# A change to a kernel

A Trainium2 kernel in Tile for eight cores. Each change is traced through the code before it is run; then its result is given, and at the end why.

## The inputs

From the reference program:

~~~python
kernel_name = 'mk_conv_attn_hybrid_d2_conv_nhwc768_r4_fec9df'
~~~

The reference program's inputs, by name, type and shape, before any split over the cores:

~~~text
x: bfloat16 [4, 16, 16, 192]
L0_conv_gate_w: bfloat16 [8, 192]
L0_conv_fc1_w: bfloat16 [8, 512, 192]
L0_conv_fc1_b: bfloat16 [8, 512]
L0_conv_fc2_w: bfloat16 [8, 192, 512]
L0_conv_fc2_b: bfloat16 [8, 192]
L0_conv_w1_w: bfloat16 [512, 192]
L0_conv_w1_b: bfloat16 [512]
L0_conv_w3_w: bfloat16 [512, 192]
L0_conv_w3_b: bfloat16 [512]
L0_conv_w2_w: bfloat16 [192, 512]
L0_conv_w2_b: bfloat16 [192]
L1_attn_w_qkv: bfloat16 [576, 192]
L1_attn_w_out: bfloat16 [192, 192]
L1_attn_b_out: bfloat16 [192]
L1_ffn_w_gate: bfloat16 [192, 16]
L1_ffn_expert_bias: bfloat16 [16]
L1_ffn_wg: bfloat16 [16, 192, 384]
L1_ffn_wu: bfloat16 [16, 192, 384]
L1_ffn_wd: bfloat16 [16, 384, 192]
L1_ffn_swg: bfloat16 [192, 384]
L1_ffn_swu: bfloat16 [192, 384]
L1_ffn_swd: bfloat16 [384, 192]
~~~

## The kernel

This version passes the check below.

~~~python
import numpy as np
import ml_dtypes
from concourse import mybir
import concourse.bass as bass
from concourse.libnrt import PhysicalAddress
from concourse.masks import make_identity
from concourse.replica_groups import get_dma_mask_from_physical, logical_to_physical_core_id
F32 = mybir.dt.float32
BF = mybir.dt.bfloat16
HF = mybir.dt.float16
ACT = mybir.ActivationFunctionType
ALU = mybir.AluOpType
AX = mybir.AxisListType
PE_POOL = mybir.EngineType.Pool
GROUPS = [list(range(8))]
LN2_A, LN2_B = 1.1142578125, 0.6220703125
def input_shard_spec():
    b = ("core_a", "core_b")
    return {
        "x": (b, None, None, None),
        "L0_conv_fc1_w": ("hbm", None, None),
        "L0_conv_fc1_b": ("hbm", None),
        "L0_conv_fc2_w": ("hbm", None, None),
        "L0_conv_fc2_b": ("hbm", None),
        "L0_conv_w1_w": ("hbm", None),
        "L0_conv_w1_b": ("hbm",),
        "L0_conv_w3_w": ("hbm", None),
        "L0_conv_w3_b": ("hbm",),
        "L0_conv_w2_w": (None, "hbm"),
    }
PLAN = (
    "e1 m2 D0 f04 e2 m3 D1 e3 m4 D2 x0 T0 f33 e4 m5 x1 T1 D3 e5 f32 D4 x2 T2 C0 D5 v0 f42 x3 T3 c1 c2 x4 T4 P0 P1 P2 c3 x5 c4 P3 P4 n0"
    " T5 f03 c5 P5 f12 n1"
)
def pair_matrices():
    m = np.zeros((64, 2, 128), np.float32)
    for p in range(64):
        for q in range(128):
            if p // 2 == (q % 64) // 2:
                m[p, 0, q] = 0.5
                m[p, 1, q] = 0.5 if p % 2 == 0 else -0.5
    return m
def kernel(tc, ins, outs):
    nc = tc.nc
    same = (np.arange(128)[:, None] % 32) == (np.arange(128)[None, :] % 32)
    mask_np = np.concatenate([same * 1.0, same * -LN2_B], 1).astype(np.float16)
    pm_dram = nc.inline_tensor(pair_matrices().reshape(64, 256))
    mask_dram = nc.inline_tensor(mask_np)
    with tc.sbuf_pool(name="sb", bufs=1) as sb, tc.sbuf_pool(name="rot", bufs=3) as rot:
        rcv = sb.tile([128, 2, 2, 192], F32, name="rcv")
        oall = sb.tile([128, 8, 192], BF, name="oall")
        warm = sb.tile([128, 512], BF, name="warm")
        nc.vector.memset(warm[:], 0.0)
        nc.vector.memset(oall[:], 0.0)
        with tc.collective(
            replica_groups=GROUPS, shared_outs=[rcv[:], oall[:]], sems=2
        ) as cc:
            with tc.manual_schedule():
                body(tc, nc, cc, sb, rot, ins, outs, rcv, oall, pm_dram, mask_dram, warm)
def body(tc, nc, cc, sb, rot, ins, outs, rcv, oall, pm_dram, mask_dram, warm):
    V, S, T, G = nc.vector, nc.scalar, nc.tensor, nc.gpsimd
    x16 = sb.tile([128, 2, 192], BF, name="x16")
    nc.sync.dma_start(
        out=x16[:], in_=ins["x"].rearrange("o h w c -> (o h w) c").rearrange("(p j) c -> p j c", j=2)
    )
    w13 = sb.tile([128, 2, 2, 192], BF, name="w13")
    S.dma_start(out=w13[:, 0], in_=ins["L0_conv_w1_w"].rearrange("(p i) c -> p i c", i=2))
    S.dma_start(out=w13[:, 1], in_=ins["L0_conv_w3_w"].rearrange("(p i) c -> p i c", i=2))
    pm = sb.tile([64, 2, 128], F32, name="pm")
    nc.sync.dma_start(out=pm[:], in_=pm_dram[:, :].rearrange("p (a b) -> p a b", a=2))
    w2a = sb.tile([128, 256], BF, name="w2a")
    w2b = sb.tile([64, 256], BF, name="w2b")
    S.dma_start(out=w2a[:], in_=ins["L0_conv_w2_w"][0:128, :])
    S.dma_start(out=w2b[:], in_=ins["L0_conv_w2_w"][128:192, :])
    S.preload_act_table(ACT.Gelu)
    wf1 = sb.tile([128, 4, 4, 192], BF, name="wf1")
    wf2a = sb.tile([128, 4, 512], BF, name="wf2a")
    wf2b = sb.tile([128, 2, 512], BF, name="wf2b")
    b1 = sb.tile([128, 4, 4], BF, name="b1")
    f1w, f2w = ins["L0_conv_fc1_w"], ins["L0_conv_fc2_w"]
    for pr in range(2):
        es = slice(2 * pr, 2 * pr + 2)
        for e in (2 * pr, 2 * pr + 1):
            nc.sync.dma_start(out=wf1[:, e], in_=f1w[e].rearrange("(p i) c -> p i c", i=4))
        nc.sync.dma_start(out=wf2a[:, es], in_=f2w[es, 0:128, :].rearrange("e c i -> c e i"))
        for a in range(2):
            nc.sync.dma_start(out=wf2b[64 * a : 64 * a + 64, pr], in_=f2w[2 * pr + a, 128:192, :])
    ident = sb.tile([128, 128], BF, name="ident")
    make_identity(nc, ident[:])
    mhalf = sb.tile([128, 1], F32, name="mhalf")
    G.memset(mhalf[:], -0.5)
    epst = sb.tile([128, 1], F32, name="epst")
    G.memset(epst[:], 1e-5)
    waug = sb.tile([128, 2, 5], HF, name="waug")
    G.memset(waug[:], 0.5)
    pid = G.partition_id()
    gw = sb.tile([8, 192], BF, name="gw")
    G.dma_start(out=gw[0:4], in_=ins["L0_conv_gate_w"][bass.ds((pid % 2) * 4, 4), :])
    G.dma_start(out=gw[4:8], in_=ins["L0_conv_gate_w"][bass.ds(4 - (pid % 2) * 4, 4), :])
    b13 = sb.tile([128, 2, 2], BF, name="b13")
    G.dma_start(out=b13[:, 0], in_=ins["L0_conv_w1_b"].rearrange("(p i) -> p i", i=2))
    G.dma_start(out=b13[:, 1], in_=ins["L0_conv_w3_b"].rearrange("(p i) -> p i", i=2))
    identh = sb.tile([128, 128], HF, name="identh")
    V.tensor_copy(out=identh[:], in_=ident[:])
    identl = sb.tile([128, 128], HF, name="identl")
    V.tensor_scalar(out=identl[:], in0=ident[:], scalar1=LN2_A, scalar2=None, op0=ALU.mult)
    def tr2(out, lo, hi=None, ident=ident):
        hi = lo if hi is None else hi
        p = lo.shape[0]
        T.transpose(out[0:64], lo, ident[0:p, 0:p])
        T.transpose(out[64:128], hi, ident[0:p, 0:p])
    z = sb.tile([128, 2, 192], F32, name="z")
    wqkT = sb.tile([128, 3, 2, 8, 32], BF, name="wqkT")
    vv = sb.tile([128, 2, 12, 17], HF, name="vv")
    wvT = sb.tile([128, 3, 96], BF, name="wvT")
    woT = sb.tile([96, 2, 192], BF, name="woT")
    with tc.psum_pool(name="psA", bufs=2) as pa:
        def dummies(n, ps):
            for _ in range(n):
                T.matmul(ps[:, 0:512], lhsT=warm[:, 0:128], rhs=warm[:], start=True, stop=True)
        dps = pa.tile([128, 512], F32, name="dps", tag="o")
        dummies(5, dps)
        gps = pa.tile([128, 4], F32, name="gps", tag="o")
        xTl = pa.tile([64, 3, 256], BF, name="xTl", tag="fb")
        for k in range(3):
            for j in range(2):
                T.transpose(xTl[:, k, j * 128 : j * 128 + 128], x16[:, j, k::3], ident[:])
        xTp = pa.tile([128, 3, 256], BF, name="xTp", tag="fa")
        for k in range(3):
            for j in range(2):
                tr2(xTp[:, k, j * 128 : j * 128 + 128], x16[:, j, k::3])
        st6 = sb.tile([64, 2, 6], F32, name="st6")
        mv = sb.tile([64, 2], F32, name="mv")
        xflat = xTl[:].rearrange("p k t -> p (k t)")
        for h in range(2):
            V.bn_stats(out=st6[:, h, :], in_=xflat[:, 384 * h : 384 * h + 384])
        V.bn_aggr(out=mv[:], in_=st6[:].rearrange("p a b -> p (a b)"))
        def tr_batch(items):
            ps = pa.tile([128, 8, 128], BF, name="tps", tag="tp")
            for n, a in enumerate(items):
                if isinstance(a, tuple):
                    tr2(ps[:, n, :], *a)
                else:
                    T.transpose(ps[:, n, :], a, ident[:])
            return ps
        def pk(ap, k):
            return ap.rearrange("p a c -> p (a c)")[:, k::3]
        w13T = sb.tile([128, 2, 3, 128], BF, name="w13T")
        ps = tr_batch([pk(w13[:, g], k) for g in range(2) for k in range(3)])
        S.copy(out=w13T[:].rearrange("p g k c -> p (g k) c"), in_=ps[:, 0:6, :])
        T.matmul(gps[:, 1:2], lhsT=pm[:, 0, :], rhs=epst[0:64], start=True, stop=False, skip_group_check=True)
        T.matmul(gps[:, 0:2], lhsT=pm[:, 0, :], rhs=mv[:, 0:2], start=False, stop=True, skip_group_check=True)
        T.matmul(gps[:, 2:3], lhsT=pm[:, 1, :], rhs=mv[:, 0:1], start=False, stop=True, skip_group_check=True)
        gr = sb.tile([128, 1], F32, name="gr")
        gs = sb.tile([128, 3], F32, name="gs")
        V.tensor_copy(out=gs[:], in_=gps[:, 0:3])
        V.scalar_tensor_tensor(out=gr[:], in0=gs[:, 2:3], scalar=gs[:, 2:3], in1=gs[:, 1:2], op0=ALU.mult, op1=ALU.add)
        rs = sb.tile([128, 1], F32, name="rs")
        G.tensor_tensor(out=rs[:], in0=gr[:], in1=mhalf[:], op=ALU.pow)
        G.dma_start(out=b1[:], in_=ins["L0_conv_fc1_b"].rearrange("e (p i) -> p e i", i=4))
        bb = sb.tile([5, 192], BF, name="bb")
        G.dma_start(out=bb[0:4], in_=ins["L0_conv_fc2_b"][:, :])
        G.dma_start(out=bb[4:5], in_=ins["L0_conv_w2_b"][:].unsqueeze(0))
        maskt = sb.tile([128, 256], HF, name="maskt")
        G.dma_start(out=maskt[:], in_=mask_dram[:, :])
        bo = sb.tile([128, 192], BF, name="bo")
        G.dma_start(out=bo[:], in_=ins["L1_attn_b_out"][:].partition_broadcast(128))
        wgt = sb.tile([64, 3, 16], BF, name="wgt")
        G.dma_start(out=wgt[:], in_=ins["L1_ffn_w_gate"].rearrange("(p k) e -> p k e", k=3))
        eb = sb.tile([128, 16], BF, name="eb")
        G.dma_start(out=eb[:], in_=ins["L1_ffn_expert_bias"][:].partition_broadcast(128))
        G.memset(wqkT[:], 0.0)
        G.memset(vv[:, :, :, 16:17], 1.0)
        f1T = sb.tile([128, 4, 6, 128], BF, name="f1T")
        f2T = sb.tile([128, 4, 4, 192], BF, name="f2T")
        def ev(eng, out, in_):
            if eng is S:
                S.copy(out=out, in_=in_)
            else:
                V.tensor_copy(out=out, in_=in_)
        def prep1(x, e):
            ps = tr_batch([pk(wf1[:, x, 2 * i : 2 * i + 2], k) for i in range(2) for k in range(3)])
            ev(e, f1T[:, x], ps[:, 0:6])
        def prep3(pr, e):
            es = slice(2 * pr, 2 * pr + 2)
            ps = tr_batch([wf2b[:, pr, ic::4] for ic in range(4)])
            ev(e, f2T[:, es, :, 128:192], ps[:, 0:4, :].rearrange("p i (e c) -> p e i c", e=2))
        def prep4(pr, e):
            es = slice(2 * pr, 2 * pr + 2)
            ps = tr_batch([wf2a[:, e_, ic::4] for e_ in (2 * pr, 2 * pr + 1) for ic in range(4)])
            ev(e, f2T[:, es, :, 0:128], ps[:].rearrange("p (e i) c -> p e i c", e=2))
        prep1(0, S)
        w2T = sb.tile([128, 2, 192], BF, name="w2T")
        gwT = sb.tile([64, 3, 8], BF, name="gwT")
        ps = pa.tile([128, 512], BF, name="tps2", tag="o")
        for ic in range(2):
            T.transpose(ps[:, 192 * ic : 192 * ic + 128], w2a[:, ic::2], ident[:])
            T.transpose(ps[:, 192 * ic + 128 : 192 * ic + 192], w2b[:, ic::2], ident[0:64, 0:64])
        prep1(1, S)
        for k in range(3):
            T.transpose(ps[0:64, 384 + 8 * k : 392 + 8 * k], gw[:, k::3], ident[0:8, 0:8])
        dps = pa.tile([128, 512], F32, name="dps2", tag="fb")
        dummies(5, dps)
        xnT = sb.tile([128, 3, 256], HF, name="xnT")
        for k in range(3):
            V.tensor_scalar(
                out=xnT[:, k, :], in0=xTp[:, k, :], scalar1=gs[:, 0:1], scalar2=rs[:],
                op0=ALU.subtract, op1=ALU.mult,
            )
        V.tensor_copy(out=gwT[:].rearrange("p a c -> p (a c)"), in_=ps[0:64, 384:408])
        V.tensor_copy(out=w2T[:].rearrange("p a c -> p (a c)"), in_=ps[:, 0:384])
        hs = sb.tile([128, 2, 256], HF, name="hs")
        pgu = [pa.tile([128, 2, 256], F32, name=f"pgu{a}", tag="f" + "ab"[a]) for a in range(2)]
        for g in range(2):
            for k in range(3):
                for a in range(2):
                    T.matmul(pgu[a][:, g], lhsT=w13T[64 * a : 64 * a + 64, g, k], rhs=xnT[64 * a : 64 * a + 64, k],
                             start=(k == 0), stop=(k == 2))
        lgp = pa.tile([128, 2, 8], F32, name="lgp", tag="o")
        for j in range(2):
            for k in range(3):
                T.matmul(
                    lgp[:, j, :], lhsT=xnT[0:64, k, j * 128 : j * 128 + 128], rhs=gwT[:, k, :],
                    start=(k == 0), stop=(k == 2),
                )
        gg = sb.tile([128, 2, 256], HF, name="gg")
        for ic in range(2):
            S.activation(out=gg[:, ic], in_=pgu[ic][:, 0], func=ACT.Gelu, bias=b13[:, 0, ic : ic + 1])
        hh = [sb.tile([128, 4, 256], HF, name=f"hh{e}") for e in range(4)]
        def fc1(e):
            pp = [pa.tile([128, 2, 256], F32, name=f"pf{a}", tag="f" + "ab"[a]) for a in range(2)]
            for i in range(2):
                for k in range(3):
                    for a in range(2):
                        T.matmul(
                            pp[a][:, i], lhsT=f1T[64 * a : 64 * a + 64, e, i * 3 + k],
                            rhs=xnT[64 * a : 64 * a + 64, k], start=(k == 0), stop=(k == 2),
                        )
            return pp
        def gelu(e, pp):
            for i in range(2):
                for a in range(2):
                    ic = 2 * i + a
                    S.activation(out=hh[e][:, ic], in_=pp[a][:, i], func=ACT.Gelu, bias=b1[:, e, ic : ic + 1])
        w8 = sb.tile([128, 2, 8], F32, name="w8")
        pos = {}
        def fc2(e, acc=True):
            po = pos[e] = pa.tile([128, 2, 192], F32, name="po", tag="o")
            for j in range(2):
                for ic in range(4):
                    T.matmul(po[:, j], lhsT=hh[e][:, ic, j * 128 : j * 128 + 128], rhs=f2T[:, e, ic],
                             start=(ic == 0), stop=(ic == 3))
            if acc:
                fc2_acc(e)
        def fc2_acc(e):
            po = pos.pop(e)
            for j in range(2):
                V.scalar_tensor_tensor(
                    out=z[:, j], in0=po[:, j], scalar=w8[:, j, e : e + 1], in1=z[:, j],
                    op0=ALU.mult, op1=ALU.add,
                )
        lg = sb.tile([128, 2, 8], F32, name="lg")
        V.tensor_copy(out=lg[:], in_=lgp[:])
        pp0 = fc1(0)
        m8 = sb.tile([128, 2, 8], F32, name="m8")
        nm = sb.tile([128, 2], F32, name="nm")
        th = sb.tile([128, 2, 8], F32, name="th")
        ge = sb.tile([128, 2, 8], F32, name="ge")
        for j in range(2):
            V.max(out=m8[:, j, :], in_=lg[:, j, :])
        for j in range(2):
            V.tensor_scalar(out=nm[:, j : j + 1], in0=m8[:, j, 0:1], scalar1=m8[:, j, 1:2], scalar2=-0.5,
                            op0=ALU.add, op1=ALU.mult)
        for j in range(2):
            V.tensor_scalar(out=ge[:, j], in0=lg[:, j], scalar1=m8[:, j, 1:2], scalar2=0.5,
                            op0=ALU.is_ge, op1=ALU.mult)
        for ic in range(2):
            V.scalar_tensor_tensor(
                out=hs[:, ic], in0=pgu[ic][:, 1], scalar=b13[:, 1, ic : ic + 1], in1=gg[:, ic],
                op0=ALU.add, op1=ALU.mult,
            )
        gelu(0, pp0)
        for j in range(2):
            S.activation(out=th[:, j, :], in_=lg[:, j, :], func=ACT.Tanh, bias=nm[:, j : j + 1], scale=1.0)
        prep3(0, V)
        prep4(0, V)
        pp1 = fc1(1)
        gelu(1, pp1)
        for j in range(2):
            V.scalar_tensor_tensor(out=w8[:, j], in0=th[:, j], scalar=1.0, in1=ge[:, j], op0=ALU.add, op1=ALU.mult)
        V.tensor_copy(out=waug[:, :, 0:4], in_=w8[:, :, 0:4])
        prep1(2, V)
        po = pa.tile([128, 2, 192], F32, name="po", tag="o")
        for j in range(2):
            for ic in range(2):
                T.matmul(po[:, j], lhsT=hs[:, ic, j * 128 : j * 128 + 128], rhs=w2T[:, ic],
                         start=(ic == 0 and j == 0), stop=False, skip_group_check=True)
        prep1(3, V)
        pp2 = fc1(2)
        gelu(2, pp2)
        wTp = pa.tile([5, 2, 128], HF, name="wTp", tag="tp")
        for j in range(2):
            T.transpose(wTp[:, j, :], waug[:, j, :], identh[:])
        wT = sb.tile([5, 2, 128], HF, name="wT")
        V.tensor_copy(out=wT[:], in_=wTp[:])
        fc2(0, False)
        for j in range(2):
            T.matmul(po[:, j], lhsT=wT[:, j, :], rhs=bb[:], start=False, stop=True, skip_group_check=True)
        V.scalar_tensor_tensor(out=z[:], in0=x16[:], scalar=0.5, in1=po[:], op0=ALU.mult, op1=ALU.add)
        fc2_acc(0)
        pp3 = fc1(3)
        gelu(3, pp3)
        prep3(1, V)
        prep4(1, V)
        fc2(1)
        fc2(2)
        fc2(3)
        wqk_n = sb.tile([96, 2, 2, 192], BF, name="wqk_n")
        wv_n = sb.tile([96, 2, 192], BF, name="wv_n")
        wo_n = sb.tile([96, 2, 192], BF, name="wo_n")
        wqkv = ins["L1_attn_w_qkv"]
        nc.sync.dma_start(out=wqk_n[:], in_=wqkv[0:384, :].rearrange("(m b r) c -> r m b c", m=2, b=2))
        nc.sync.dma_start(out=wv_n[:], in_=wqkv[384:576, :].rearrange("(b r) c -> r b c", b=2))
        nc.sync.dma_start(out=wo_n[:], in_=ins["L1_attn_w_out"].rearrange("(b r) c -> r b c", b=2))
        NE = 17
        wgu = sb.tile([128, NE, 3, 384], BF, name="wgu")
        wd = sb.tile([128, NE, 3, 192], BF, name="wd")
        nc.sync.dma_start(out=wgu[0:64, 16], in_=ins["L1_ffn_swg"].rearrange("(p k) i -> p k i", k=3))
        nc.sync.dma_start(out=wgu[64:128, 16], in_=ins["L1_ffn_swu"].rearrange("(p k) i -> p k i", k=3))
        nc.sync.dma_start(out=wd[:, 16], in_=ins["L1_ffn_swd"].rearrange("(p k) c -> p k c", k=3))
        for e in range(0, 16, 4):
            if e == 4:
                late = []
            for o in range(2):
                es = slice(e + o, e + o + 3, 2)
                h0, h1 = slice(0, 64), slice(64, 128)
                hg, hu = (h0, h1) if o == 0 else (h1, h0)
                d = nc.sync.dma_start(out=wgu[hg, es], in_=ins["L1_ffn_wg"][es].rearrange("e (p k) i -> p e k i", k=3))
                if e == 4 and o == 0:
                    late.append(d)
                nc.sync.dma_start(out=wgu[hu, es], in_=ins["L1_ffn_wu"][es].rearrange("e (p k) i -> p e k i", k=3))
            es = slice(e, e + 4)
            nc.sync.dma_start(out=wd[:, es], in_=ins["L1_ffn_wd"][es].rearrange("e (p k) c -> p e k c", k=3))
        id96 = ident[0:96, 0:96]
        ps = pa.tile([128, 6, 96], BF, name="tpq", tag="tp")
        for m in range(2):
            for k in range(3):
                T.transpose(ps[:, m * 3 + k, :], pk(wqk_n[:, m], k), id96)
        for m in range(2):
            S.activation(
                out=wqkT[:, :, m, 0:6, 0:16],
                in_=ps[:, 3 * m : 3 * m + 3, :].rearrange("p k (h d) -> p k h d", h=6),
                func=ACT.Copy, scale=(0.25, 1.0)[m],
            )
        ps = pa.tile([128, 3, 96], BF, name="tpv", tag="tp")
        for k in range(3):
            T.transpose(ps[:, k], pk(wv_n[:], k), id96)
        S.copy(out=wvT[:], in_=ps[:])
        ps = pa.tile([96, 2, 192], BF, name="tpo", tag="tp")
        for b in range(2):
            for c in range(2):
                T.transpose(ps[:, c, b * 96 : b * 96 + 96], wo_n[:, b, c * 96 : c * 96 + 96], id96)
        S.copy(out=woT[:], in_=ps[:])
        S.preload_act_table_set("natural_log_exp_and_others")
        dps = pa.tile([128, 512], F32, name="dps", tag="o")
        dummies(8, dps)
    for arm in tc.SwitchCoreId([PE_POOL], n=128):
        j = arm.logical % 2
        me, peer = arm.pa.pnc, arm.pa.pnc ^ 1
        tr = []
        for n, (dst, core) in enumerate([(1, peer), (1, peer), (0, me), (0, me)]):
            slot = n % 2
            dj = j if core == me else 1 - j
            tile_ = dj if slot == 0 else 1 - dj
            tr.append(
                bass.RemoteDMATransfer(
                    dma_engine_mask=0xF << (4 * n),
                    srcs=[z[:, tile_, :]],
                    dsts=[bass.Dst(rcv[:, dst, slot, :], rid=arm.pa.rid, pnc=core, write_sem=cc.sems[0].sem)],
                    alu_op=bass.HOSTGEN_ALU_COPY,
                )
            )
        cc.remote_dma_fused(tr)
    cc.wait_inc(cc.sems[0], 16, acquire=[rcv[:]])
    with tc.psum_pool(name="psB", bufs=1) as pb:
        SC = {}
        zz = [pb.tile([128, 512], F32, name=f"z{a}") for a in range(2)]
        z0, z1 = zz[0][:], zz[1][:]
        t = [sb.tile([128, 192], F32, name=f"t{s}") for s in range(2)]
        xn = [sb.tile([128, 192], HF, name=f"xn{s}") for s in range(2)]
        st2 = sb.tile([128, 2, 6], F32, name="st2")
        mv2 = sb.tile([128, 2, 2], F32, name="mv2")
        lnv = sb.tile([128, 2], F32, name="lnv")
        rs2 = sb.tile([128, 2], F32, name="rs2")
        t0 = V.tensor_tensor(out=t[0][:], in0=rcv[:, 0, 0], in1=rcv[:, 1, 0], op=ALU.add)
        tc.add_manual_dep(
            late[0].ins, t0.ins.name,
            mybir.DependencyInfo(mybir.DependencyClass.Sync, mybir.DependencyReason.DATA),
            reason="bulk weight loads follow the pair exchange",
        )
        G.tensor_tensor(out=t[1][:], in0=rcv[:, 0, 1], in1=rcv[:, 1, 1], op=ALU.add)
        for s in range(2):
            V.bn_stats(out=st2[:, s, :], in_=t[s][:])
            V.bn_aggr(out=mv2[:, s, :], in_=st2[:, s, :])
            S.activation(out=lnv[:, s : s + 1], in_=mv2[:, s, 1:2], func=ACT.Ln, bias=epst[:])
            S.activation(out=rs2[:, s : s + 1], in_=lnv[:, s : s + 1], func=ACT.Exp, scale=-0.5)
        def log_mask(g):
            SC[g] = pb.tile([128, 2, 256], F32, name=f"S{g}", tag=f"S{g}")
            T.matmul(SC[g][:, :, 0:128], lhsT=identl[:], rhs=maskt[:, 128:256].unsqueeze(1).to_broadcast([128, 2, 128]),
                     start=True, stop=False, skip_group_check=True)
        for g in range(4):
            log_mask(g)
        xaT = sb.tile([128, 3, 256], HF, name="xaT")
        for s in range(2):
            xap = zz[s][:].bitcast(HF)[:, 0:384].rearrange("p (k c) -> p k c", k=3)
            V.tensor_scalar(out=xn[s][:], in0=t[s][:], scalar1=mv2[:, s, 0:1], scalar2=rs2[:, s : s + 1],
                            op0=ALU.subtract, op1=ALU.mult)
            for k in range(3):
                tr2(xap[:, k], xn[s][:, k::3], ident=identh)
        for s in range(2):
            xap = zz[s][:].bitcast(HF)[:, 0:384].rearrange("p (k c) -> p k c", k=3)
            ev((V, S)[s], xaT[:, :, 128 * s : 128 * s + 128], xap)
        tb = sb.tile([128, 192], F32, name="tb")
        G.tensor_tensor(out=tb[:], in0=t[0][:], in1=bo[:], op=ALU.add)
        tbh = sb.tile([128, 192], BF, name="tbh")
        tbl = sb.tile([128, 192], BF, name="tbl")
        G.tensor_copy(out=tbh[:], in_=tb[:])
        G.tensor_tensor(out=tbl[:], in0=tb[:], in1=tbh[:], op=ALU.subtract)
        q0T = [sb.tile([128, 128], HF, name=f"q0T{a}") for a in range(2)]
        k0T = [sb.tile([128, 256], HF, name=f"k0T{a}") for a in range(2)]
        qk1T = [sb.tile([128, 384], HF, name=f"qk1T{a}") for a in range(2)]
        kps = [pb.tile([128, 256], F32, name=f"kp{a}", tag=f"S{4 + a}") for a in range(2)]
        qk1p = [z[:, 128:512] for z in (z0, z1)]
        def qk(m, w, dst):
            for k in range(3):
                for a in range(2):
                    rows = slice(64 * a, 64 * a + 64)
                    T.matmul(dst[a], lhsT=wqkT[rows, k, m, 4 * w : 4 * w + 4].rearrange("p h d -> p (h d)"),
                             rhs=xaT[rows, k, 0 : (256 if m else 128)], start=(k == 0), stop=(k == 2))
        def scores(g):
            i = g % 4
            rows = slice(32 * i, 32 * i + 16)
            for u in range(2):
                q_, k_ = (q0T[u][rows], k0T[u][rows]) if g < 4 else (qk1T[u][rows, 0:128], qk1T[u][rows, 128:384])
                T.matmul(SC[g][:, u], lhsT=q_, rhs=k_, start=False, stop=True, skip_group_check=True)
        def fill(n, tag):
            fp = pb.tile([128, 512], F32, name="fill", tag=tag)
            for _ in range(n):
                T.matmul(fp[:], lhsT=warm[:, 0:128], rhs=warm[:], start=True, stop=True)
        vps = [z0[:, 0:192], z1[:, 0:192]]
        ops = z1[:, 256:460].rearrange("p (h d) -> p h d", h=12)
        head_of = [0, 6, 1, 7, 2, 8, 3, 9, 4, 10, 5, 11]
        nm1 = sb.tile([128, 12], F32, name="nm1")
        sm1 = sb.tile([128, 12], F32, name="sm1")
        sm = sb.tile([128, 12], F32, name="sm")
        rr = sb.tile([128, 6, 2, 2], F32, name="rr")
        E = [sb.tile([128, 2, 256], HF, name=f"E{g}") for g in range(6)]
        U = [sb.tile([128, 2, 256], HF, name=f"U{g}") for g in range(6)]
        P = [sb.tile([128, 2, 256], HF, name=f"P{g}") for g in range(6)]
        PT = [sb.tile([128, 4, 128], HF, name=f"PT{g}") for g in range(6)]
        pool_scaled = [True, True, True, True, True, False]
        def st_max(g):
            V.tensor_reduce(out=nm1[:, 2 * g : 2 * g + 2], in_=SC[g][:], axis=AX.X, op=ALU.max, negate=True)
        def st_exp(g):
            for i in range(2):
                h = 2 * g + i
                S.activation(out=E[g][:, i], in_=SC[g][:, i], func=ACT.Exp,
                             bias=nm1[:, h : h + 1], accum_out=sm1[:, h : h + 1])
        def st_sum(g):
            hs_ = slice(2 * g, 2 * g + 2)
            for i in range(2):
                h = 2 * g + i
                mx = rot.tile([128, 128], HF, name="mx")
                V.tensor_tensor_reduce(out=mx[:], in0=E[g][:, i, 0:128], in1=maskt[:, 0:128], scale=1.0,
                                       scalar=sm1[:, h : h + 1], op0=ALU.mult, op1=ALU.add,
                                       accum_out=sm[:, h : h + 1])
            V.reciprocal(out=rr[:, g, 0], in_=sm[:, hs_])
            if not pool_scaled[g]:
                V.tensor_scalar(out=rr[:, g, 1], in0=rr[:, g, 0], scalar1=-1.0, scalar2=None, op0=ALU.mult)
            if pool_scaled[g]:
                for i in range(2):
                    G.tensor_scalar(out=U[g][:, i], in0=E[g][:, i], scalar1=-1.0,
                                    scalar2=rr[:, g, 0, i : i + 1], op0=ALU.add, op1=ALU.mult)
        def st_exp2(g):
            if pool_scaled[g]:
                S.activation(out=P[g][:], in_=U[g][:], func=ACT.Exp)
            else:
                for i in range(2):
                    S.activation(out=P[g][:, i], in_=E[g][:, i], func=ACT.Exp, bias=rr[:, g, 1, i : i + 1],
                                 scale=rr[:, g, 0, i : i + 1])
        def st_pv(g):
            ptp = pb.tile([128, 4, 128], HF, name=f"ptp{g}", tag=f"S{g}")
            for i in range(2):
                for s in range(2):
                    T.transpose(ptp[:, 2 * i + s], P[g][:, i, s * 128 : s * 128 + 128], identh[:])
            return ptp
        def st_ev(g, eng=V):
            ev(eng, PT[g][:], ptps[g][:])
        def st_pv2(g):
            for i in range(2):
                h = head_of[2 * g + i]
                for s in range(2):
                    T.matmul(ops[:, h], lhsT=PT[g][:, 2 * i + s], rhs=vv[:, s, h],
                             start=(s == 0), stop=(s == 1))
        qk(0, 0, [z0[:, 0:128], z1[:, 0:128]])
        qk(1, 0, [p[:] for p in kps])
        for a in range(2):
            V.tensor_copy(out=q0T[a][:], in_=zz[a][:, 0:128])
        S.copy(out=k0T[0][:], in_=kps[0][:])
        V.tensor_copy(out=k0T[1][:], in_=kps[1][:])
        qk(0, 1, [p[:, 0:128] for p in qk1p])
        qk(1, 1, [p[:, 128:384] for p in qk1p])
        for a in range(2):
            S.copy(out=qk1T[a][:], in_=qk1p[a])
        for g in range(4):
            scores(g)
        st_max(0)
        st_exp(0)
        st_max(1)
        for g in (4, 5):
            log_mask(g)
        for g in (4, 5):
            scores(g)
        for s in range(2):
            for k in range(3):
                for a in range(2):
                    T.matmul(vps[a][:, s * 96 : s * 96 + 96], lhsT=xaT[64 * a : 64 * a + 64, k, s * 128 : s * 128 + 128],
                             rhs=wvT[64 * a : 64 * a + 64, k], start=(k == 0), stop=(k == 2))
        ptps = {}
        def vv_evac(_):
            for a in range(2):
                V.tensor_copy(out=vv[:, :, 6 * a : 6 * a + 6, 0:16],
                              in_=vps[a].rearrange("p (s h d) -> p s h d", s=2, h=6))
        def st_tr(g):
            ptps[g] = st_pv(g)
        r2 = sb.tile([128, 12], F32, name="r2")
        ao = sb.tile([128, 192], HF, name="ao")
        ops2, r22 = ops.rearrange("p (a h) d -> p a h d", a=2), r2[:].rearrange("p (a h) -> p a h", a=2)
        ao2 = ao[:].rearrange("p (a h d) -> p a h d", a=2, h=6)
        def normalize(part):
            hs_ = (slice(0, 5), slice(5, 6))[part]
            V.reciprocal(out=r22[:, :, hs_], in_=ops2[:, :, hs_, 16])
            V.tensor_tensor(out=ao2[:, :, hs_], in0=ops2[:, :, hs_, 0:16],
                            in1=r22[:, :, hs_].unsqueeze(3).to_broadcast([128, 2, 5 - 4 * part, 16]), op=ALU.mult)
        steps = dict(f=lambda n: fill(n % 10, f"S{n // 10}"), n=normalize, e=st_exp, D=st_sum, m=st_max, v=vv_evac, x=st_exp2, T=st_tr, c=st_ev, C=lambda g: st_ev(g, S), P=st_pv2)
        for w in PLAN.split():
            steps[w[0]](int(w[1:]))
        accA, accB = z1[:, 0:192], z0[:, 0:192]
        for a in range(2):
            T.matmul(accA, lhsT=ident[:], rhs=(tbh, tbl)[a][:], start=(a == 0), stop=False, skip_group_check=True)
        aop = zz[0][0:96].bitcast(HF)[:, 0:256].rearrange("p (c n) -> p c n", c=2)
        for c in range(2):
            T.transpose(aop[:, c], ao[:, c * 96 : c * 96 + 96], identh[:])
        aoT = sb.tile([96, 2, 128], HF, name="aoT")
        V.tensor_copy(out=aoT[:], in_=aop)
        fill(2, "S2")
        for c in range(2):
            T.matmul(accA, lhsT=aoT[:, c], rhs=woT[:, c], start=False, stop=(c == 1), skip_group_check=True)
        fill(6, "S3")
        xn3 = sb.tile([128, 192], HF, name="xn3")
        st3 = sb.tile([128, 6], F32, name="st3")
        mv3 = sb.tile([128, 3], F32, name="mv3")
        V.bn_stats(out=st3[:], in_=accA)
        V.bn_aggr(out=mv3[:, 0:2], in_=st3[:])
        rs3 = sb.tile([128, 1], F32, name="rs3")
        S.activation(out=mv3[:, 2:3], in_=mv3[:, 1:2], func=ACT.Ln, bias=epst[:])
        S.activation(out=rs3[:], in_=mv3[:, 2:3], func=ACT.Exp, scale=-0.5)
        S.preload_act_table(ACT.Silu)
        V.tensor_scalar(out=xn3[:], in0=accA, scalar1=mv3[:, 0:1], scalar2=rs3[:],
                        op0=ALU.subtract, op1=ALU.mult)
        xfp = z0.bitcast(HF)[:, 512:896].rearrange("p (k c) -> p k c", k=3)
        xfT = sb.tile([128, 3, 128], HF, name="xfT")
        for k in range(3):
            tr2(xfp[:, k], xn3[:, k::3], ident=identh)
        V.tensor_copy(out=xfT[:], in_=xfp)
        fgp = z0[:, 448:464]
        for k in range(3):
            T.matmul(fgp, lhsT=xfT[0:64, k], rhs=wgt[:, k], start=(k == 0), stop=(k == 2))
        bc = sb.tile([128, 8, 128], HF, name="bc")
        xs = sb.tile([128, 8, 3, 128], HF, name="xs")
        order = [16] + list(range(16))
        def gu_mm(n, cs, slot):
            e = order[n]
            hg, hu = (slice(64, 128), slice(0, 64)) if e % 2 else (slice(0, 64), slice(64, 128))
            gp = pb.tile([128, 3, 128], F32, name="gp", tag=f"S{slot}")
            up = pb.tile([128, 3, 128], F32, name="up", tag=f"S{3 + slot}")
            for c in cs:
                for k in range(3):
                    T.matmul(gp[:, c], lhsT=wgu[hg, e, k, c::3], rhs=xfT[hg, k], start=(k == 0), stop=(k == 2))
                    T.matmul(up[:, c], lhsT=wgu[hu, e, k, c::3],
                             rhs=xfT[hu, k] if n < 3 else xs[hu, e // 2, k], start=(k == 0), stop=(k == 2))
            return gp, up
        def act(gp, cs):
            sg = rot.tile([128, 3, 128], BF, name="sg")
            S.activation(out=sg[:, cs], in_=gp[:, cs], func=ACT.Silu)
            return sg
        def mul(up, sg, cs):
            hf = rot.tile([128, 3, 128], BF, name="hf")
            V.tensor_tensor(out=hf[:, cs], in0=up[:, cs], in1=sg[:, cs], op=ALU.mult)
            return hf
        def down(n, hf, cs):
            e = order[n]
            for c in cs:
                if n >= 15:
                    T.matmul(accB, lhsT=hf[:, c], rhs=wd[:, e, c], start=False, stop=(n == 16 and c == 2),
                             skip_group_check=True)
                    continue
                for a, acc in ((0, accA), (1, accB)):
                    T.matmul(acc, lhsT=hf[64 * a : 64 * a + 64, c], rhs=wd[64 * a : 64 * a + 64, e, c],
                             start=(n == 0 and c == 0 and a == 1), stop=(n == 14 and c == 2 and a == 0),
                             skip_group_check=True)
        C3, ALL = range(3), slice(0, 3)
        g0_, u0_ = gu_mm(0, C3, 0)
        f8 = sb.tile([128, 8], F32, name="f8")
        fn = sb.tile([128, 1], F32, name="fn")
        ft = sb.tile([128, 16], F32, name="ft")
        fg = sb.tile([128, 16], F32, name="fg")
        cb = sb.tile([128, 16], HF, name="cb")
        fl = sb.tile([128, 16], F32, name="fl")
        V.tensor_tensor(out=fl[:], in0=fgp, in1=eb[:], op=ALU.add)
        V.max(out=f8[:], in_=fl[:])
        V.tensor_scalar(out=fn[:], in0=f8[:, 0:1], scalar1=f8[:, 1:2], scalar2=-0.5, op0=ALU.add, op1=ALU.mult)
        V.tensor_scalar(out=fg[:], in0=fl[:], scalar1=f8[:, 1:2], scalar2=0.5, op0=ALU.is_ge, op1=ALU.mult)
        g1_, u1_ = gu_mm(1, C3, 1)
        S.activation(out=ft[:], in_=fl[:], func=ACT.Tanh, bias=fn[:], scale=1.0)
        s0_ = act(g0_, ALL)
        V.scalar_tensor_tensor(out=cb[:], in0=ft[:], scalar=1.0, in1=fg[:], op0=ALU.add, op1=ALU.mult)
        h0_ = mul(u0_, s0_, ALL)
        def bcast(bp, pair):
            e = 2 * pair
            T.matmul(bp[0:64], lhsT=cb[:, e + 1 : e + 2].to_broadcast([128, 64]), rhs=identh[:], start=True, stop=True)
            T.matmul(bp[64:128], lhsT=cb[:, e : e + 1].to_broadcast([128, 64]), rhs=identh[:], start=True, stop=True)
        def scale_x(n, src=None):
            src = bc[:, n] if src is None else src
            V.tensor_tensor(out=xs[:, n], in0=xfT[:], in1=src.unsqueeze(1).to_broadcast([128, 3, 128]), op=ALU.mult)
        def post(hf, e):
            h2 = rot.tile([128, 3, 128], BF, name="h2", bufs=2)
            V.tensor_tensor(out=h2[:], in0=hf[:], in1=bc01[:, e : e + 1].to_broadcast([128, 3, 128]), op=ALU.mult)
            return h2
        bcast(z0[:, 0:128], 1)
        bp01 = z0[:, 128:384].rearrange("p (e c) -> p e c", e=2)
        for e in range(2):
            T.matmul(bp01[:, e], lhsT=cb[:, e : e + 1].to_broadcast([128, 128]), rhs=identh[:], start=True, stop=True)
        bps = [pb.tile([128, 3, 128], F32, name="bp", tag=f"S{t_}") for t_ in (2, 5)]
        for q in range(2):
            for n in range(3):
                bcast(bps[q][:, n], 2 + 3 * q + n)
        s1_ = act(g1_, ALL)
        bc01 = sb.tile([128, 2, 128], HF, name="bc01")
        S.copy(out=bc01[:], in_=bp01)
        scale_x(1, z0[:, 0:128])
        S.copy(out=bc[:, 2:5], in_=bps[0][:])
        S.copy(out=bc[:, 5:8], in_=bps[1][:])
        g2_, u2_ = gu_mm(2, C3, 0)
        h1_ = post(mul(u1_, s1_, ALL), 0)
        scale_x(2)
        down(0, h0_, C3)
        s2_ = act(g2_, ALL)
        h2_ = post(mul(u2_, s2_, ALL), 1)
        hfs = {1: h1_, 2: h2_}
        SLOT = (2, 1, 0)
        for n in range(3, 17):
            last = n == 16
            cs, sl = (range(2), slice(0, 2)) if last else (C3, ALL)
            gp, up = gu_mm(n, cs, SLOT[n % 3])
            sg = act(gp, sl)
            hfs[n] = mul(up, sg, sl)
            if n % 2 == 1 and n < 13:
                scale_x((n + 3) // 2)
            if last:
                gp, up = gu_mm(n, range(2, 3), SLOT[(n + 1) % 3])
                sg = act(gp, slice(2, 3))
                hl_ = mul(up, sg, slice(2, 3))
                down(14, hfs.pop(14), C3)
            if n != 15 and not last:
                down(n - 2, hfs.pop(n - 2), C3)
            if n == 15:
                down(13, hfs.pop(13), C3)
        oa = sb.tile([128, 192], F32, name="oa")
        o = sb.tile([128, 192], BF, name="o")
        S.copy(out=oa[:], in_=accA)
        down(15, hfs.pop(15), C3)
        down(16, hfs.pop(16), range(2))
        down(16, hl_, range(2, 3))
        V.tensor_tensor(out=o[:], in0=accB, in1=oa[:], op=ALU.add)
    for arm in tc.SwitchCoreId([PE_POOL], n=256):
        lg_, r = arm.logical, arm.logical % 8
        tgt = logical_to_physical_core_id(lg_ - r, arm.node_id_4, trn_type="TRN2")
        m = get_dma_mask_from_physical(int(arm) % 128, tgt)
        m = sum(1 << i for i in [i for i in range(16) if m >> i & 1][:8])
        pa_ = PhysicalAddress.from_phys(tgt, node_id=arm.node_id_4)
        cc.remote_dma(oall[:, r, :], o[:], remote_sem=cc.sems[1], pid=pa_.pnc, routing_id=pa_.rid, dma_engine_mask=m)
        if r == 0:
            cc.wait_inc(cc.sems[1], 64, acquire=[oall[:]])
    nc.sync.dma_start(
        out=outs[0].rearrange("b h w c -> (b h w) c").rearrange("(b p j) c -> p b j c", b=4, j=2),
        in_=oall[:].rearrange("p (b j) c -> p b j c", b=4),
    )
~~~

## The check

Each version is built for the chip and then run in the instruction-level simulator with its race detector on. The run must end, and the outputs must be finite and agree with the reference within bounds. A version can fail by a data race, a semaphore race, a deadlock, NaN or inf, wrong values, a read of memory that it has not written, or a refusal by the build. The simulator fills memory that was never written with NaN and refuses most reads of bytes that still belong to an earlier tile. Tile gives a tile its slot at its first write; tiles of one tag take their slots in the order in which the code first writes them, while other ready work may be reordered; a deadlock over slots is found when the kernel is built.

## Change 1, to the kernel above

~~~diff
--- before.py
+++ after.py
@@ -1,3 +1,4 @@
+from contextlib import ExitStack
 import numpy as np
 import ml_dtypes
 from concourse import mybir
@@ -52,39 +53,30 @@
         warm = sb.tile([128, 512], BF, name="warm")
         nc.vector.memset(warm[:], 0.0)
         nc.vector.memset(oall[:], 0.0)
-        with tc.collective(
-            replica_groups=GROUPS, shared_outs=[rcv[:], oall[:]], sems=2
-        ) as cc:
-            with tc.manual_schedule():
-                body(tc, nc, cc, sb, rot, ins, outs, rcv, oall, pm_dram, mask_dram, warm)
-def body(tc, nc, cc, sb, rot, ins, outs, rcv, oall, pm_dram, mask_dram, warm):
+        with tc.manual_schedule(), ExitStack() as stack:
+            body(tc, nc, stack, sb, rot, ins, outs, rcv, oall, pm_dram, mask_dram, warm)
+def body(tc, nc, stack, sb, rot, ins, outs, rcv, oall, pm_dram, mask_dram, warm):
     V, S, T, G = nc.vector, nc.scalar, nc.tensor, nc.gpsimd
     x16 = sb.tile([128, 2, 192], BF, name="x16")
     nc.sync.dma_start(
         out=x16[:], in_=ins["x"].rearrange("o h w c -> (o h w) c").rearrange("(p j) c -> p j c", j=2)
     )
     w13 = sb.tile([128, 2, 2, 192], BF, name="w13")
-    S.dma_start(out=w13[:, 0], in_=ins["L0_conv_w1_w"].rearrange("(p i) c -> p i c", i=2))
-    S.dma_start(out=w13[:, 1], in_=ins["L0_conv_w3_w"].rearrange("(p i) c -> p i c", i=2))
+    S.dma_start(out=w13[:, 0], in_=ins["L0_conv_w1_w"].rearrange("(i p) c -> p i c", i=2))
+    S.dma_start(out=w13[:, 1], in_=ins["L0_conv_w3_w"].rearrange("(i p) c -> p i c", i=2))
     pm = sb.tile([64, 2, 128], F32, name="pm")
     nc.sync.dma_start(out=pm[:], in_=pm_dram[:, :].rearrange("p (a b) -> p a b", a=2))
-    w2a = sb.tile([128, 256], BF, name="w2a")
-    w2b = sb.tile([64, 256], BF, name="w2b")
-    S.dma_start(out=w2a[:], in_=ins["L0_conv_w2_w"][0:128, :])
-    S.dma_start(out=w2b[:], in_=ins["L0_conv_w2_w"][128:192, :])
     S.preload_act_table(ACT.Gelu)
     wf1 = sb.tile([128, 4, 4, 192], BF, name="wf1")
-    wf2a = sb.tile([128, 4, 512], BF, name="wf2a")
-    wf2b = sb.tile([128, 2, 512], BF, name="wf2b")
-    b1 = sb.tile([128, 4, 4], BF, name="b1")
+    w2T = sb.tile([128, 2, 192], BF, name="w2T")
+    f2T = [sb.tile([128, 4, 384], BF, name=f"f2T{pr}") for pr in range(2)]
     f1w, f2w = ins["L0_conv_fc1_w"], ins["L0_conv_fc2_w"]
     for pr in range(2):
-        es = slice(2 * pr, 2 * pr + 2)
         for e in (2 * pr, 2 * pr + 1):
-            nc.sync.dma_start(out=wf1[:, e], in_=f1w[e].rearrange("(p i) c -> p i c", i=4))
-        nc.sync.dma_start(out=wf2a[:, es], in_=f2w[es, 0:128, :].rearrange("e c i -> c e i"))
-        for a in range(2):
-            nc.sync.dma_start(out=wf2b[64 * a : 64 * a + 64, pr], in_=f2w[2 * pr + a, 128:192, :])
+            nc.sync.dma_start(out=wf1[:, e], in_=f1w[e].rearrange("(i p) c -> p i c", i=4))
+        if pr == 0:
+            nc.sync.dma_start_transpose(out=w2T[:], in_=ins["L0_conv_w2_w"][:, :])
+        nc.sync.dma_start_transpose(out=f2T[pr][:], in_=f2w[2 * pr : 2 * pr + 2].rearrange("e c i -> (e c) i"))
     ident = sb.tile([128, 128], BF, name="ident")
     make_identity(nc, ident[:])
     mhalf = sb.tile([128, 1], F32, name="mhalf")
@@ -97,9 +89,10 @@
     gw = sb.tile([8, 192], BF, name="gw")
     G.dma_start(out=gw[0:4], in_=ins["L0_conv_gate_w"][bass.ds((pid % 2) * 4, 4), :])
     G.dma_start(out=gw[4:8], in_=ins["L0_conv_gate_w"][bass.ds(4 - (pid % 2) * 4, 4), :])
-    b13 = sb.tile([128, 2, 2], BF, name="b13")
-    G.dma_start(out=b13[:, 0], in_=ins["L0_conv_w1_b"].rearrange("(p i) -> p i", i=2))
-    G.dma_start(out=b13[:, 1], in_=ins["L0_conv_w3_b"].rearrange("(p i) -> p i", i=2))
+    bn = sb.tile([20, 128], BF, name="bn")
+    G.dma_start(out=bn[16:18], in_=ins["L0_conv_w1_b"].rearrange("(i p) -> i p", i=2))
+    G.dma_start(out=bn[18:20], in_=ins["L0_conv_w3_b"].rearrange("(i p) -> i p", i=2))
+    G.dma_start(out=bn[0:16], in_=ins["L0_conv_fc1_b"].rearrange("e (i p) -> (e i) p", i=4))
     identh = sb.tile([128, 128], HF, name="identh")
     V.tensor_copy(out=identh[:], in_=ident[:])
     identl = sb.tile([128, 128], HF, name="identl")
@@ -121,19 +114,17 @@
         dps = pa.tile([128, 512], F32, name="dps", tag="o")
         dummies(5, dps)
         gps = pa.tile([128, 4], F32, name="gps", tag="o")
-        xTl = pa.tile([64, 3, 256], BF, name="xTl", tag="fb")
-        for k in range(3):
-            for j in range(2):
-                T.transpose(xTl[:, k, j * 128 : j * 128 + 128], x16[:, j, k::3], ident[:])
+        xj = [(k, j) for k in range(3) for j in range(2)]
+        xTl = [pa.tile([64, 3, 128], BF, name=f"xTl{h}", tag="fb") for h in range(2)]
+        for n, (k, j) in enumerate(xj):
+            T.transpose(xTl[n // 3][:, n % 3], x16[:, j, k::3], ident[:])
         xTp = pa.tile([128, 3, 256], BF, name="xTp", tag="fa")
-        for k in range(3):
-            for j in range(2):
-                tr2(xTp[:, k, j * 128 : j * 128 + 128], x16[:, j, k::3])
+        for k, j in xj:
+            tr2(xTp[:, k, j * 128 : j * 128 + 128], x16[:, j, k::3])
         st6 = sb.tile([64, 2, 6], F32, name="st6")
         mv = sb.tile([64, 2], F32, name="mv")
-        xflat = xTl[:].rearrange("p k t -> p (k t)")
         for h in range(2):
-            V.bn_stats(out=st6[:, h, :], in_=xflat[:, 384 * h : 384 * h + 384])
+            V.bn_stats(out=st6[:, h, :], in_=xTl[h][:].rearrange("p n t -> p (n t)"))
         V.bn_aggr(out=mv[:], in_=st6[:].rearrange("p a b -> p (a b)"))
         def tr_batch(items):
             ps = pa.tile([128, 8, 128], BF, name="tps", tag="tp")
@@ -146,8 +137,10 @@
         def pk(ap, k):
             return ap.rearrange("p a c -> p (a c)")[:, k::3]
         w13T = sb.tile([128, 2, 3, 128], BF, name="w13T")
-        ps = tr_batch([pk(w13[:, g], k) for g in range(2) for k in range(3)])
-        S.copy(out=w13T[:].rearrange("p g k c -> p (g k) c"), in_=ps[:, 0:6, :])
+        def prep13(g):
+            ps = tr_batch([pk(w13[:, g], k) for k in range(3)])
+            S.copy(out=w13T[:, g], in_=ps[:, 0:3, :])
+        prep13(0)
         T.matmul(gps[:, 1:2], lhsT=pm[:, 0, :], rhs=epst[0:64], start=True, stop=False, skip_group_check=True)
         T.matmul(gps[:, 0:2], lhsT=pm[:, 0, :], rhs=mv[:, 0:2], start=False, stop=True, skip_group_check=True)
         T.matmul(gps[:, 2:3], lhsT=pm[:, 1, :], rhs=mv[:, 0:1], start=False, stop=True, skip_group_check=True)
@@ -157,7 +150,6 @@
         V.scalar_tensor_tensor(out=gr[:], in0=gs[:, 2:3], scalar=gs[:, 2:3], in1=gs[:, 1:2], op0=ALU.mult, op1=ALU.add)
         rs = sb.tile([128, 1], F32, name="rs")
         G.tensor_tensor(out=rs[:], in0=gr[:], in1=mhalf[:], op=ALU.pow)
-        G.dma_start(out=b1[:], in_=ins["L0_conv_fc1_b"].rearrange("e (p i) -> p e i", i=4))
         bb = sb.tile([5, 192], BF, name="bb")
         G.dma_start(out=bb[0:4], in_=ins["L0_conv_fc2_b"][:, :])
         G.dma_start(out=bb[4:5], in_=ins["L0_conv_w2_b"][:].unsqueeze(0))
@@ -172,7 +164,6 @@
         G.memset(wqkT[:], 0.0)
         G.memset(vv[:, :, :, 16:17], 1.0)
         f1T = sb.tile([128, 4, 6, 128], BF, name="f1T")
-        f2T = sb.tile([128, 4, 4, 192], BF, name="f2T")
         def ev(eng, out, in_):
             if eng is S:
                 S.copy(out=out, in_=in_)
@@ -181,41 +172,30 @@
         def prep1(x, e):
             ps = tr_batch([pk(wf1[:, x, 2 * i : 2 * i + 2], k) for i in range(2) for k in range(3)])
             ev(e, f1T[:, x], ps[:, 0:6])
-        def prep3(pr, e):
-            es = slice(2 * pr, 2 * pr + 2)
-            ps = tr_batch([wf2b[:, pr, ic::4] for ic in range(4)])
-            ev(e, f2T[:, es, :, 128:192], ps[:, 0:4, :].rearrange("p i (e c) -> p e i c", e=2))
-        def prep4(pr, e):
-            es = slice(2 * pr, 2 * pr + 2)
-            ps = tr_batch([wf2a[:, e_, ic::4] for e_ in (2 * pr, 2 * pr + 1) for ic in range(4)])
-            ev(e, f2T[:, es, :, 0:128], ps[:].rearrange("p (e i) c -> p e i c", e=2))
+        prep13(1)
         prep1(0, S)
-        w2T = sb.tile([128, 2, 192], BF, name="w2T")
+        prep1(1, S)
         gwT = sb.tile([64, 3, 8], BF, name="gwT")
-        ps = pa.tile([128, 512], BF, name="tps2", tag="o")
-        for ic in range(2):
-            T.transpose(ps[:, 192 * ic : 192 * ic + 128], w2a[:, ic::2], ident[:])
-            T.transpose(ps[:, 192 * ic + 128 : 192 * ic + 192], w2b[:, ic::2], ident[0:64, 0:64])
-        prep1(1, S)
+        bT = sb.tile([128, 20], F32, name="bT")
+        ps = pa.tile([128, 64], BF, name="tps2", tag="o")
         for k in range(3):
-            T.transpose(ps[0:64, 384 + 8 * k : 392 + 8 * k], gw[:, k::3], ident[0:8, 0:8])
-        dps = pa.tile([128, 512], F32, name="dps2", tag="fb")
-        dummies(5, dps)
+            T.transpose(ps[0:64, 8 * k : 8 * k + 8], gw[:, k::3], ident[0:8, 0:8])
+        T.transpose(ps[:, 32:52], bn[:], ident[0:20, 0:20])
         xnT = sb.tile([128, 3, 256], HF, name="xnT")
         for k in range(3):
             V.tensor_scalar(
                 out=xnT[:, k, :], in0=xTp[:, k, :], scalar1=gs[:, 0:1], scalar2=rs[:],
                 op0=ALU.subtract, op1=ALU.mult,
             )
-        V.tensor_copy(out=gwT[:].rearrange("p a c -> p (a c)"), in_=ps[0:64, 384:408])
-        V.tensor_copy(out=w2T[:].rearrange("p a c -> p (a c)"), in_=ps[:, 0:384])
+        V.tensor_copy(out=gwT[:].rearrange("p a c -> p (a c)"), in_=ps[0:64, 0:24])
+        V.tensor_copy(out=bT[:], in_=ps[:, 32:52])
         hs = sb.tile([128, 2, 256], HF, name="hs")
         pgu = [pa.tile([128, 2, 256], F32, name=f"pgu{a}", tag="f" + "ab"[a]) for a in range(2)]
-        for g in range(2):
-            for k in range(3):
+        for k in range(3):
+            for g in range(2):
                 for a in range(2):
                     T.matmul(pgu[a][:, g], lhsT=w13T[64 * a : 64 * a + 64, g, k], rhs=xnT[64 * a : 64 * a + 64, k],
-                             start=(k == 0), stop=(k == 2))
+                             start=(k == 0 and g == 0), stop=(k == 2), skip_group_check=True)
         lgp = pa.tile([128, 2, 8], F32, name="lgp", tag="o")
         for j in range(2):
             for k in range(3):
@@ -225,7 +205,7 @@
                 )
         gg = sb.tile([128, 2, 256], HF, name="gg")
         for ic in range(2):
-            S.activation(out=gg[:, ic], in_=pgu[ic][:, 0], func=ACT.Gelu, bias=b13[:, 0, ic : ic + 1])
+            S.activation(out=gg[:, ic], in_=pgu[ic][:, 0], func=ACT.Gelu, bias=bT[:, 16 + ic : 17 + ic])
         hh = [sb.tile([128, 4, 256], HF, name=f"hh{e}") for e in range(4)]
         def fc1(e):
             pp = [pa.tile([128, 2, 256], F32, name=f"pf{a}", tag="f" + "ab"[a]) for a in range(2)]
@@ -241,14 +221,14 @@
             for i in range(2):
                 for a in range(2):
                     ic = 2 * i + a
-                    S.activation(out=hh[e][:, ic], in_=pp[a][:, i], func=ACT.Gelu, bias=b1[:, e, ic : ic + 1])
+                    S.activation(out=hh[e][:, ic], in_=pp[a][:, i], func=ACT.Gelu, bias=bT[:, 4 * e + ic : 4 * e + ic + 1])
         w8 = sb.tile([128, 2, 8], F32, name="w8")
         pos = {}
         def fc2(e, acc=True):
             po = pos[e] = pa.tile([128, 2, 192], F32, name="po", tag="o")
             for j in range(2):
                 for ic in range(4):
-                    T.matmul(po[:, j], lhsT=hh[e][:, ic, j * 128 : j * 128 + 128], rhs=f2T[:, e, ic],
+                    T.matmul(po[:, j], lhsT=hh[e][:, ic, j * 128 : j * 128 + 128], rhs=f2T[e // 2][:, ic, 192 * (e % 2) : 192 * (e % 2) + 192],
                              start=(ic == 0), stop=(ic == 3))
             if acc:
                 fc2_acc(e)
@@ -276,19 +256,20 @@
                             op0=ALU.is_ge, op1=ALU.mult)
         for ic in range(2):
             V.scalar_tensor_tensor(
-                out=hs[:, ic], in0=pgu[ic][:, 1], scalar=b13[:, 1, ic : ic + 1], in1=gg[:, ic],
+                out=hs[:, ic], in0=pgu[ic][:, 1], scalar=bT[:, 18 + ic : 19 + ic], in1=gg[:, ic],
                 op0=ALU.add, op1=ALU.mult,
             )
         gelu(0, pp0)
         for j in range(2):
             S.activation(out=th[:, j, :], in_=lg[:, j, :], func=ACT.Tanh, bias=nm[:, j : j + 1], scale=1.0)
-        prep3(0, V)
-        prep4(0, V)
         pp1 = fc1(1)
         gelu(1, pp1)
         for j in range(2):
             V.scalar_tensor_tensor(out=w8[:, j], in0=th[:, j], scalar=1.0, in1=ge[:, j], op0=ALU.add, op1=ALU.mult)
-        V.tensor_copy(out=waug[:, :, 0:4], in_=w8[:, :, 0:4])
+        G.tensor_copy(out=waug[:, :, 0:4], in_=w8[:, :, 0:4])
+        cc = stack.enter_context(
+            tc.collective(replica_groups=GROUPS, shared_outs=[rcv[:], oall[:]], sems=2)
+        )
         prep1(2, V)
         po = pa.tile([128, 2, 192], F32, name="po", tag="o")
         for j in range(2):
@@ -310,8 +291,6 @@
         fc2_acc(0)
         pp3 = fc1(3)
         gelu(3, pp3)
-        prep3(1, V)
-        prep4(1, V)
         fc2(1)
         fc2(2)
         fc2(3)
~~~

### Trace

1. Hunks in order.
- `ExitStack` is imported. The collective is no longer opened around `body`; `stack` is passed in its place.
- `w13`, `wf1` rows load as "(i p)" rather than "(p i)".
- `w2a`, `w2b`, `wf2a`, `wf2b`, `b1` go. `w2T` and two `f2T{pr}` [128, 4, 384] are filled by `dma_start_transpose` on sync.
- `b13` and `b1` become `bn` [20, 128], later `bT` [128, 20] F32.
- `xTl` becomes two tiles of tag "fb"; `bn_stats` reads each.
- `w13` transposes split into `prep13(0)`, `prep13(1)`, tag "tp".
- `prep3`, `prep4` and the middle `dummies(5)` go. `tps2` shrinks to [128, 64].
- The `pgu` loop is now k outer, with one start per bank.
- The biases of both gelu sites and `hs` read `bT`; `fc2` indexes `f2T[e // 2]`.
- The `waug` copy moves to G; the collective is entered right after it.

2. Does the new row order stay consistent through the conv branch? `w13[p, g, i, c]` now holds hidden unit 128i+p. `pk` flattens (i, c) and steps by 3: element n has i = n//64 and c = 3(n%64)+k. So `w13T[64a + c', g, k, p]` belongs to hidden 128a+p. The moving operand `xnT[64a.., k]` carries channel 3c'+k in both halves. `pgu[a]` partition p is hidden 128a+p. Its biases: `bn[16:18]` is "(i p) -> i p", so `bT[:, 16 + ic]` at p is w1_b[128ic+p], and `bT[:, 18 + ic]` the same for w3_b. These agree.

3. The second factor is `rhs=w2T[:, ic]`, whose partition p must be column 128ic+p of w2. The source is [192, 256], the destination [128, 2, 192]. A transpose with columns cut into blocks of 128 gives out[p, ic, c] = in[c, 128ic+p], which matches; the interleaved reading (2p+ic) would not. The builder's treatment of a 3-D destination is not printed. The shape order, block index in the middle, fits the blocked reading, so no fault is shown here.

4. Experts: `wf1[p, e, i]` is hidden 128i+p. `prep1` takes pairs 2i, 2i+1, so `f1T[64a.., e, 3i+k]` yields hidden 128(2i+a)+p in `pp[a][:, i]`. `gelu` sets ic = 2i+a and bias `bT[:, 4*e+ic]`; `bn` row 4e+ic is fc1_b[e, 128ic..]. First, e=0 ic=0: column 0. Middle, e=2 ic=1: column 9. Last, e=3 ic=3: column 15, below 16. `f2T[pr]` is the transpose of rows (e c), 384 by 512: e=3 reads `f2T[1][:, ic, 192:384]`, that is expert 3. All four indices line up.

5. Are the DMA transposes legal? The Trainium skill's DMA page asks for HWDGE, an SBUF destination, 2-byte elements, a partition dim in multiples of 16, and 32-byte alignment. They go out on `nc.sync`; 192 and 384 are multiples of 16, 256 and 512 of 128. The weights already land in BF tiles by sync DMA, which cannot cast, so they are 2-byte. All three are on one stream, so two transposing streams never meet. Later readers of `w2T` and `f2T` go through tile tracking.

6. Can the transposes meet remote writes? The Trainium skill's hang page tells of a cycle when a core sends and receives remote writes while it transposes. The collective's entry is now traced after every transpose, and Tile serializes transposes against remote-DMA sends. A peer's ready signal may arrive while this core still transposes, but this core's own sends come after its transposes, so the cycle of cores does not close. The sync loads behind them do not wait on G, so holding G there forms no loop.

7. Is `cc` bound before use? It is entered inside the `psA` block and used only after it. The stack closes at the end of the `with` line in `kernel`, after `body` returns, thus after the final output DMA is traced. The memset of `oall` precedes entry; `rcv` has no earlier access. The life of `cc` overlaps that of `psA` without nesting, and opens under `manual_schedule`; whether the builder objects is unseen.

8. PSUM slots, two per tag. "fb": `xTl0` slot 0, `xTl1` slot 1, `pgu1` takes 0 after the first `bn_stats`, `pf1` of expert 0 takes 1 after the second, expert 1 waits for `hs`, expert 2 for gelu 0. `hs` waits for `gg` on S, ahead of gelu 0; no T instruction needed by it lies behind expert 1's matmuls. "fa": `xTp`, `pgu0`, then `pf0` takes `xTp`'s slot after `xnT`. "tp": `prep13(0)`, `prep13(1)`, `prep1(0)` after the first S copy, `prep1(1)` after the second, `prep1(2)` after `prep1(0)`'s evacuation, and so on. "o": `dps`, `gps`, `tps2`, `lgp`, `po`, `po(0)`; conv `po` needs the V copies of `gwT` and `bT`, which come earlier on V. No cycle.

9. Statistics: n = 0..5 over (0,0),(0,1),(1,0),(1,1),(2,0),(2,1); tile n//3, column block n%3. Each half has 3·128 = 384 written elements, all read by its `bn_stats`. The last, n=5, writes `xTl[1][:, 2]`. Complete, with nothing unwritten read.

10. Do the interleaved `pgu` groups lose a partial sum? Per bank a: k=0 g=0 has start and clears the bank's 2 KiB of bits, writing columns 0..255. k=0 g=1 has no start, finds clear bits in 256..511 and overwrites. k=1 and k=2 add to both. A start on g=1 would not have harmed column data but would have cleared g=0's bits; `start=(k == 0 and g == 0)` avoids it. Each a has its own bank, so row tiles 0 and 64 do not share one.

11. `tps2`: the gate transposes write columns 0..23 on 64 partitions, `bn` writes 32..51 on 128. Offset 64 bytes, 20 elements, so even pairs, word-aligned. The later transpose clears bits, not data. Columns 24..31 are never read. `ident[0:20, 0:20]` matches K = 20. All rows 0..19 of `bn` come from three G DMAs, placed before `rs` on G, so T waiting for them cannot block what they need.

12. `G.tensor_copy` reads `w8` F32 and writes `waug` HF, both SBUF: legal for GpSimd. G waits for V's `w8`, which needs `th` on S; neither needs later G work. `wTp` reads `waug` afterwards. Column 4 keeps the 0.5 memset.

13. Leftover names: `b1`, `b13`, `w2a`, `wf2a`, `prep3`, `prep4` have no remaining use; `es` is reassigned before its later uses. SBUF shrinks.

14. Weighing: layouts, accumulate flags, slots and queues all hold on the printed lines. The riskiest new accesses are the transposed `f2T`/`w2T`, closed by the "(i p)" loads matching blocks of 128 columns, and then the late collective entry, closed by its position after the transposes. The remaining doubt is builder behaviour on both. The forecast is a pass.

Verdict before the run: it passes the check (chance of passing: 76 in 100).

### Result

The version passed the check.

## Why change 1 passed

A near version failed with a data race:

~~~text
   bass_rust.RaceCondition: Serialization hazard on a cycle of cores: each core sends the next a remote DMA, all can be in flight at once, and on each core one crossbar transpose can be in flight together with the DMA that arrives and the one it sends.
   core 0 > core 1: I-108 (complete once core 1's semaphore $255 >= 16); core 1's transpose I-126 (complete once core 1's semaphore $113 >= 16)
   core 1 > core 0: I-108 (complete once core 0's semaphore $255 >= 10); core 0's transpose I-126 (complete once core 0's semaphore $113 >= 16)
~~~

From that version to this one:

~~~diff
--- before.py
+++ after.py
@@ -1,2 +1,3 @@
+from contextlib import ExitStack
 import numpy as np
 import ml_dtypes
@@ -53,10 +54,7 @@
         nc.vector.memset(warm[:], 0.0)
         nc.vector.memset(oall[:], 0.0)
-        with tc.collective(
-            replica_groups=GROUPS, shared_outs=[rcv[:], oall[:]], sems=2
-        ) as cc:
-            with tc.manual_schedule():
-                body(tc, nc, cc, sb, rot, ins, outs, rcv, oall, pm_dram, mask_dram, warm)
-def body(tc, nc, cc, sb, rot, ins, outs, rcv, oall, pm_dram, mask_dram, warm):
+        with tc.manual_schedule(), ExitStack() as stack:
+            body(tc, nc, stack, sb, rot, ins, outs, rcv, oall, pm_dram, mask_dram, warm)
+def body(tc, nc, stack, sb, rot, ins, outs, rcv, oall, pm_dram, mask_dram, warm):
     V, S, T, G = nc.vector, nc.scalar, nc.tensor, nc.gpsimd
     x16 = sb.tile([128, 2, 192], BF, name="x16")
@@ -269,5 +267,8 @@
         for j in range(2):
             V.scalar_tensor_tensor(out=w8[:, j], in0=th[:, j], scalar=1.0, in1=ge[:, j], op0=ALU.add, op1=ALU.mult)
-        V.tensor_copy(out=waug[:, :, 0:4], in_=w8[:, :, 0:4])
+        G.tensor_copy(out=waug[:, :, 0:4], in_=w8[:, :, 0:4])
+        cc = stack.enter_context(
+            tc.collective(replica_groups=GROUPS, shared_outs=[rcv[:], oall[:]], sems=2)
+        )
         prep1(2, V)
         po = pa.tile([128, 2, 192], F32, name="po", tag="o")
~~~

The riskiest place is the pairing of crossbar transposes with the collective's remote writes. `tc.collective(...)` is now entered after `w2T` and both `f2T` tiles have had their `dma_start_transpose` traced. Tile serializes transposes against remote-DMA sends, so each core's sends follow its own transposes. A peer's signal may still arrive during a transpose, but then this core has no send in flight, and the cycle of cores named by the message and by the Trainium skill's page on debugging hangs cannot close.

The near version entered the collective before `body`. Its message gives I-108 on cores 0 and 1 as the remote DMA, each core sending to the other, and I-126 as the transpose. Likely I-108 is the collective's ready signal at entry and I-126 one of the later-traced transposes. The message completes each I-108 by a semaphore on the receiving core, and nothing printed makes the sender's transposes wait for that landing, so the send, the arrival and a transpose can be in flight together on both cores.

`G.tensor_copy` also holds Pool until `w8` is ready. `w8` does not depend on `w2T` or `f2T`, so by data that line alone orders nothing against the crossbar transposes; whether the pass needs it is not run.

On a chip. No chip run of this version is shown, and a pass in the simulator leaves that open.

The trace in hindsight. Step 6 decided it: "this core's own sends come after its transposes", the same hazard the near version met. It tests only the cycle of cores, not the cycle of SEngines. Step 5 is false in one detail: "The weights already land in BF tiles by sync DMA". The fc2 weights did, but `w2a` and `w2b` came through `S.dma_start`; they were BF tiles all the same, so the conclusion stands. Steps 3 and 7 rested on unprinted builder behaviour: the reading of a 3-D transpose destination and the late, un-nested entry under `manual_schedule`. The pass settles both for the build and simulator. Step 6 is too broad in "The sync loads behind them do not wait on G": `late[0]` waits for `t0`, which needs the exchange sent from Pool, and the sync loads behind it follow. Pool needs none of those loads before the exchange, so there is still no loop. The other recounts hold.

To carry over. When loads become crossbar transposes in a kernel with remote writes, check that each core's first remote send, ready signals at collective entry included, is ordered after its own transposes.
